# Graph attention with edge softmax, then a routed mixture-of-experts feed-forward

A Trainium2 kernel in raw Bass, and a series of changes to it. Each change is traced through the code, then its result is given.

DVE normalises the node rows into `xn`; PE transposes each tile into a PSUM bank, the scalar queue copies it to `xnT`, and PE multiplies it by `va` to give scores that land in `score_all`. Pool gathers source rows by indirect DMA, while DVE builds one-hot matrices from `node_ids` that let PE and then DVE pick the destination scores; segmented scans on DVE and an `Exp` on the scalar engine then give `alpha`. PE sums the weighted edge rows in a ring of PSUM accumulators, projects them with `W_sb`, and runs router and experts tile by tile. Buffers such as `work` and `expert_w` are shared by several stages. Each engine runs its own queue, and counted semaphores such as `consts_ready`, `xnT_done` and `score_copied` order the queues.

## The inputs

The reference program's inputs, by name, type and shape:

~~~text
x: float32 [3125, 256]
src: int32 [50000]
dst: int32 [50000]
L0_gnn_W: float32 [256, 2048]
L0_gnn_att_src: float32 [8, 256]
L0_gnn_att_dst: float32 [8, 256]
L0_gnn_bias: float32 [256]
L0_ffn_router_w: float32 [8, 256]
L0_ffn_w1: float32 [8, 256, 256]
L0_ffn_b1: float32 [8, 256]
L0_ffn_w2: float32 [8, 256, 256]
L0_ffn_b2: float32 [8, 256]
~~~

## The kernel

This version passes the check below. Parts that the changes do not touch are left out, as marked.

~~~python
from contextlib import ExitStack
import concourse.bass as bass
from concourse import mybir
F32 = mybir.dt.float32
I32 = mybir.dt.int32
U32 = mybir.dt.uint32
U8 = mybir.dt.uint8
ALU = mybir.AluOpType
ACT = mybir.ActivationFunctionType
AX_X = mybir.AxisListType.X
P = 128
BIG = 1e30
LN_EPS = 1e-5
SOFTMAX_EPS = 1e-16
NEG_SLOPE = 0.2
RSQRT_MAGIC = float(0x5F3759DF)
NEWTON_STEPS = 3
STAGE2_LINKS = 8
INV_SQRT_LINKS = 4 + 3 * NEWTON_STEPS
CHUNKS = 16
HOME = 32
UNIT = 4
SPREAD = 24
OVER = SPREAD - UNIT
SLOTS = HOME + OVER
HOMES = P // HOME
G_RING = 16
HALF = 8
A_RING = 8
GROUP = 4
ACC_RING = 4
SCORE_LAG = 2
UNROLL = 5
def gat_moe_kernel(nc, x, src, dst, W, att_src, att_dst, gnn_bias, router_w, w1, b1, w2, b2, out):
    N, D = x.shape
    E = src.shape[0]
    H, C = att_src.shape
    NX = router_w.shape[0]
    TILES = -(-N // P)
    FULL = N // P
    LAST = N - FULL * P
    EC = E // CHUNKS
    BLK = P - 3
    KB = EC // BLK
    NB = E // BLK
    NS = TILES * HOMES
    assert EC * CHUNKS == E and KB * BLK == EC and H * CHUNKS == P and D == 2 * P
    assert D == 2 * P and C == D and NB % G_RING == 0 and TILES % UNROLL == 0 and KB % UNROLL == 0
    assert TILES % 2 == 1 and HOMES == ACC_RING and NS <= P and SLOTS * H <= 512 and HOME == 32
    BANK = 512 // (UNIT * H)
    MAX_PLACE = (ACC_RING - 1) * 2 * BANK + HOME // UNIT - 1
    assert MAX_PLACE < 128 and UNIT == 4 and BANK == 16
    ROW = D + H
    node_table = nc.dram_tensor("node_table", [TILES * P, ROW], F32).ap()
    edge_rows = nc.dram_tensor("edge_rows", [CHUNKS, KB, P, D], F32).ap()
    agg_table = nc.dram_tensor("agg_table", [TILES, P, 2 * H * P], F32).ap()
    with ExitStack() as ctx:
        def sb(name, shape, dt=F32):
            return ctx.enter_context(nc.sbuf_tensor(name, shape, dt))
        def sem(name):
            return ctx.enter_context(nc.semaphore(name))
        x_all = sb("x_all", [P, TILES, D])
        W_sb = sb("W_sb", [P, 2, H * C])
        expert_w = sb("expert_w", [P, 2, NX * 2 * D])
        w1_sb = expert_w[:, 0, :].rearrange("p (e k n) -> p e k n", e=NX, k=2)
        w2_sb = expert_w[:, 1, :].rearrange("p (e k n) -> p e k n", e=NX, k=2)
        lo_hot = expert_w[0:BLK, 0, 0:HALF * P].rearrange("p (c n) -> p c n", n=P)
        lo_hotT = [expert_w[:, 0, (1 + j) * HALF * P:(1 + j) * HALF * P + HALF * BLK] for j in range(2)]
        hi_picked = expert_w[0:BLK, 1, 0:HALF * TILES * H].rearrange("p (c n) -> p c n", c=HALF)
        hi_hot = expert_w[0:BLK, 1, 2048:2048 + HALF * TILES].rearrange("p (c n) -> p c n", c=HALF)
        stage1 = expert_w[:, :, :].rearrange("p a n -> p (a n)")
        xn = stage1[:, 0:TILES * D].rearrange("p (t d) -> p t d", d=D)
        reach_junk, first_home_bc, last_home_bc = (stage1[:, TILES * D + n * NB:TILES * D + (n + 1) * NB] for n in range(3))
        alpha = sb("alpha", [BLK, NB, H])
        dst_f = sb("dst_f", [BLK, NB])
        dst_rel = sb("dst_rel", [BLK, NB])
        src_k = sb("src_k", [P, KB, CHUNKS], I32)
        dst_k = sb("dst_k", [BLK, KB + 1, CHUNKS], I32)
        dst_lo = sb("dst_lo", [BLK, KB + 1, CHUNKS])
        dst_hi = sb("dst_hi", [BLK, KB + 1, CHUNKS])
        dst_far = dst_f
        node_ids = sb("node_ids", [P, TILES * P])
        ident = sb("ident", [P, P])
        first_i = sb("first_i", [1, NB], I32)
        last_i = sb("last_i", [1, NB], I32)
        place = sb("place", [1, NB], I32)
        places = sb("places", [1, NB], U8)
        home = sb("home", [1, NB], I32)
        home_f = sb("home_f", [1, NB])
        extras = sb("extras", [1, NB], I32)
        extra_before = sb("extra_before", [1, NB + 1], I32)
        span_f = sb("span_f", [1, NB // GROUP])
        far_f = sb("far_f", [1, 2, NB // G_RING])
        far = sb("far", [1, NB // G_RING], I32)
        step_cols = sb("step_cols", [P, 4])
        steps_to = sb("steps_to", [1, P], I32)
        ones_row = sb("ones_row", [1, P])
        bias_bc = sb("bias_bc", [P, D])
        router_sb = sb("router_sb", [P, 2, NX])
        b1_sb = sb("b1_sb", [P, NX, 2])
        b2_sb = sb("b2_sb", [NX, D])
        va = sb("va", [P, 2, 2 * H])
        expert_ids = sb("expert_ids", [P, NX])
        home_ids = sb("home_ids", [P, 1])
        home_ids_i = sb("home_ids_i", [P, 1], I32)
        expert_ids_i = sb("expert_ids_i", [P, NX], I32)
        zeros = sb("zeros", [P, 1])
        chain_rows = sb("chain_rows", [1, 4 * P + 4])
        SC = EC + 2
        work = sb("work", [P, 5 * SC])
        edges_i = work[0:2 * CHUNKS, 0:EC].bitcast(I32)
        edges_f = work[0:2 * CHUNKS, SC:SC + EC]
        o = 3 * SC
        att_bc = work[:, o:o + 2 * H * C].rearrange("p (a n) -> p a n", a=2)
        o += 2 * H * C
        att_junk = work[:, o:o + C]
        o += C
        ids_i = work[:, o:o + TILES * P // 2].bitcast(I32)
        assert o + TILES * P // 2 <= 5 * SC
        o = TILES * D
        row_tmp = stage1[0:1, o:o + NB].bitcast(I32)
        first_f = stage1[0:1, o + NB:o + 2 * NB]
        last_home_f = stage1[0:1, o + 2 * NB:o + 3 * NB]
        extra_sum = stage1[0:1, o + 3 * NB:o + 4 * NB + 1]
        extra_f = chain_rows[0:1, 0:NB]
        buf_E = work[:, 0:EC]
        buf_keep = work[:, SC:SC + EC + 1]
        buf_reset = work[:, 2 * SC:2 * SC + EC + 1]
        buf_F = work[:, 3 * SC:3 * SC + EC]
        buf_B = work[:, 4 * SC:4 * SC + EC]
        dst_scan = work[:, 2 * SC:2 * SC + EC + 2].bitcast(I32)
        got_rows = [work[:, 3 * SC + j * HALF * ROW:3 * SC + (j + 1) * HALF * ROW].rearrange("p (s d) -> p s d", s=HALF)
                    for j in range(2)]
        o = 0
        spread = work[0:BLK, o:o + A_RING * SPREAD * H].rearrange("p (s n) -> p s n", s=A_RING)
        o += A_RING * SPREAD * H
        extra = work[0:BLK, o:o + 2 * HOME * H].rearrange("p (s n) -> p s n", s=2)
        o += 2 * HOME * H
        h_sb = [work[:, o + j * D:o + (j + 1) * D].rearrange("p (k n) -> p k n", k=2) for j in range(3)]
        assert o + 3 * D <= SC
        o = SC
        rows = work[:, o:o + G_RING * D].rearrange("p (s d) -> p s d", s=G_RING)
        o += G_RING * D
        assert o <= 3 * SC
        o = 3 * SC
        stage = [work[:, o + j * 2 * H * P:o + (j + 1) * 2 * H * P].rearrange("p (m n) -> p m n", n=P)
                 for j in range(2)]
        o += 4 * H * P
        aggt = [work[:, a:a + 2 * H * P].rearrange("p (m n) -> p m n", n=P) for a in (SC + G_RING * D, o)]
        assert SC + G_RING * D + 2 * H * P <= 3 * SC and o + 2 * H * P <= 5 * SC
        stats = sb("stats", [P, TILES, 6])
        mean = sb("mean", [P, TILES])
# ... lines 153 to 178 left out
        banks = ctx.enter_context(nc.psum_tensor("banks", [P, 8, 512], F32))
# ... lines 180 to 230 left out
        def _(sp):
            sp.dma_start(edges_i[0:CHUNKS, :], src.rearrange("(c j) -> c j", c=CHUNKS)).then_inc(in_edges, 16)
            sp.dma_start(edges_i[CHUNKS:, :], scan_dst).then_inc(in_edges, 16)
            for row, at in ((first_i, 0), (last_i, BLK - 1)):
                sp.dma_start(row[:, :], dst.rearrange("(a b j) -> a b j", a=1, j=BLK)[:, :, at],
# ... lines 236 to 250 left out
            for h in range(H):
                r = h * CHUNKS
                sp.dma_start(dst_scan[r:r + CHUNKS, 1:EC + 1], scan_dst).then_inc(in_scan, 16)
                sp.dma_start(dst_scan[r + 1:r + CHUNKS, 0:1], scan_dst[0:CHUNKS - 1, EC - 1:EC],
                             allow_slow_non_contiguous=True).then_inc(in_scan, 16)
                sp.dma_start(dst_scan[r:r + CHUNKS - 1, EC + 1:EC + 2], scan_dst[1:CHUNKS, 0:1],
                             allow_slow_non_contiguous=True).then_inc(in_scan, 16)
            with sp.Fori(0, TILES // UNROLL) as i:
                sp.wait_ge(xn_ready, i * UNROLL + UNROLL)
                sp.dma_start(node_table[:, 0:D].rearrange("(t p) d -> p t d", p=P)[:, bass.ds(i * UNROLL, UNROLL), :],
                             xn[:, bass.ds(i * UNROLL, UNROLL), :]).then_inc(xn_stored, 16)
            sp.wait_ge(score_copied, TILES)
            sp.dma_start(node_table[:, D:].rearrange("(t p) h -> p t h", p=P), score_all[:, :, 0:H]).then_inc(tables_stored, 16)
            with sp.Fori(0, KB) as k:
                for j in range(2):
                    sp.wait_ge(got[j], k * (16 * HALF) + 16 * HALF)
                    sp.dma_start(edge_rows.rearrange("c k p d -> k p c d")[bass.ds(k, 1), :, j * HALF:(j + 1) * HALF, :]
                                 .rearrange("k p c d -> (k p) c d"), got_rows[j][:, :, 0:D]).then_inc(rows_stored[j], 16)
            for j in range(2):
                sp.wait_ge(rows_stored[j], 16 * KB)
            sp.wait_ge(scans_done, 1)
            blocks = edge_rows.rearrange("c k p d -> p (c k) d")
# ... lines 273 to 283 left out
            def load_agg(j, n):
                sp.wait_ge(stage_out[j], (n + 1) * 16)
                sp.dma_start(aggt[j].rearrange("p m n -> p (m n)"),
                             agg_table[bass.ds(n * 2 + j, 1), :, :].rearrange("t p n -> (t p) n")).then_inc(agg_in[j], 16)
            def store_out(j, n):
                sp.wait_ge(y_free, (n * 2 + (j + 1)) * NX + 3)
                sp.dma_start(out[bass.ds((n * 2 + j) * P, P), :], res[j][:, :]).then_inc(out_stored[j], 16)
# ... lines 291 to 308 left out
        def _(pool):
            count = [0]
            def link(ins):
                count[0] += 1
                ins.then_inc(pool_chain, 1)
                pool.wait_ge(pool_chain, count[0])
            pool.memset(x_all[:, FULL, :], 0.0).then_inc(x_pad, 1)
            pool.memset(dst_scan[:, 0:1], -1).then_inc(scan_pad, 1)
            pool.memset(dst_scan[:, EC + 1:EC + 2], -1).then_inc(scan_pad, 1)
            link(pool.memset(ident[:, :], 0.0))
            pool.affine_select(out=ident[:, :], in_=ident[:, :], compare_op=ALU.not_equal, fill=1.0, base=0,
                               pattern=[[-1, P]], channel_multiplier=1).then_inc(consts_ready, 1)
            link(pool.iota(expert_ids_i[:, :], pattern=[[1, NX]], base=0, channel_multiplier=0))
            pool.tensor_copy(expert_ids[:, :], expert_ids_i[:, :]).then_inc(consts_ready, 1)
            link(pool.iota(home_ids_i[:, :], pattern=[[0, 1]], base=0, channel_multiplier=1))
            pool.tensor_copy(home_ids[:, :], home_ids_i[:, :]).then_inc(consts_ready, 1)
            HALF_IDS = TILES * P // 2
            for n in range(2):
                link(pool.iota(ids_i[:, 0:HALF_IDS], pattern=[[1, HALF_IDS]], base=n * HALF_IDS, channel_multiplier=0))
                link(pool.tensor_copy(node_ids[:, n * HALF_IDS:(n + 1) * HALF_IDS], ids_i[:, 0:HALF_IDS]))
            pool.sem_inc(consts_ready, 1)
            pool.wait_ge(idx_ready, 1)
            pool.wait_ge(tables_stored, 16)
            pool.wait_ge(xn_stored, 16 * (TILES // UNROLL))
            pool.wait_ge(va_ready, 1)
            with pool.Fori(0, KB) as k:
                for j in range(2):
                    pool.wait_ge(rows_stored[j], k * 16)
                    pool.wait_ge(got_used[j], k)
                    pool.tensor_copy(idx_stage[j][:, :].unsqueeze(1), src_k[:, bass.ds(k, 1), j * HALF:(j + 1) * HALF])\
                        .then_inc(idx_staged, 1)
                    pool.wait_ge(idx_staged, k * 2 + (j + 1))
                    pool.sem_inc(pool_mark, 1)
                    for c in range(HALF):
                        pool.indirect_dma_start(got_rows[j][:, c, :], None, node_table,
                                                bass.IndirectOffsetOnAxis(idx_stage[j][:, c:c + 1], 0)).then_inc(got[j], 16)
            pool.wait_ge(in_small, 16 * 6)
            with pool.Fori(0, TILES) as t:
                pool.tensor_tensor(x_all[:, bass.ds(t, 1), :], x_all[:, bass.ds(t, 1), :], bias_bc[:, :].unsqueeze(1), ALU.add)\
                    .then_inc(bias_added, 1)
            pool.wait_ge(alpha_ready, KB)
            pool.sem_inc(spread_ready, A_RING)
            def alphas(b, blocks, width):
                return alpha[:, bass.ds(b, blocks), :].unsqueeze(2).to_broadcast([BLK, blocks, width, H])
            def spread_blocks(b, slot, blocks, blocks_done):
                at = pool.value_load(home[0:1, bass.ds(b + (blocks - 1), 1)], min_val=0, max_val=NS - 1)
# ... lines 355 to 367 left out
                pool.tensor_tensor(
                    spread[:, slot:slot + blocks, :].rearrange("p s (d h) -> p s d h", h=H),
                    hot[:, slot:slot + blocks, :].unsqueeze(3).to_broadcast([BLK, blocks, SPREAD, H]),
                    alphas(b, blocks, SPREAD), ALU.mult).then_inc(spread_ready, blocks)
                return at
            with pool.Fori(0, NB // G_RING) as i:
# ... lines 374 to 378 left out
                with pool.Else():
                    for slot in range(G_RING):
# ... lines 381 to 384 left out
                        with pool.If(more > 0):
                            with pool.Fori(0, more) as d:
# ... lines 387 to 390 left out
                                pool.tensor_tensor(
                                    extra_hot, node_ids[0:BLK, bass.ds(to * HOME, HOME)].unsqueeze(1),
                                    dst_far[:, bass.ds(b, 1)].unsqueeze(2).to_broadcast([BLK, 1, HOME]),
                                    ALU.subtract).then_inc(extra_diff_ready, 1)
                                pool.wait_ge(extra_diff_ready, n + 1)
                                pool.sem_inc(pool_mark, 1)
                                pool.tensor_single_scalar(extra_hot, extra_hot, 0.0, op=ALU.is_equal)\
                                    .then_inc(extra_hot_ready, 1)
                                pool.wait_ge(extra_hot_ready, n + 1)
                                pool.wait_ge(acc_free, at + d + 1)
                                pool.wait_ge(acc_free2, at + d + 1)
                                pool.tensor_tensor(
                                    extra[:, bass.ds(n % 2, 1), :].rearrange("p o (d h) -> p o d h", h=H),
                                    extra_hot.unsqueeze(3).to_broadcast([BLK, 1, HOME, H]),
                                    alphas(b, 1, HOME), ALU.mult).then_inc(extra_ready, 1)
        @block.tensor
        def _(pe):
            pe.wait_ge(consts_ready, 2)
            pe.wait_ge(edges_ready, 1)
            for k in range(KB):
                m = pe.transpose(bank[k // 16][0:BLK, (k % 16) * 32:(k % 16) * 32 + 32],
                                 edges_f[:, k * BLK:(k + 1) * BLK], ident[0:32, 0:32])
            m.then_inc(edgesT_done, 1)
            pe.wait_ge(home_row_ready, 1)
            for to, row in ((0, first_f), (1, home_f), (7, last_home_f)):
                m = pe.matmul(bank[to][:, 0:NB], ones_row[0:1, :], row[0:1, :], start=True, stop=True)
            m.then_inc(home_bc_done, 1)
            for n in range(TILES + SCORE_LAG):
                if n < TILES:
                    pe.wait_ge(xn_ready, n + 1)
                    if n >= UNROLL:
                        pe.wait_ge(score_copied, n + 1 - UNROLL)
                    pe.transpose(bank[2 + n % UNROLL][:, 0:P], xn[:, n, 0:P], ident[:, :])
                    pe.transpose(bank[2 + n % UNROLL][:, P:D], xn[:, n, P:D], ident[:, :]).then_inc(xnT_done, 1)
                s = n - SCORE_LAG
                if s == 0:
                    pe.wait_ge(va_ready, 1)
                if s >= 0:
                    pe.wait_ge(xnT_ready, s + 1)
                    for k in range(2):
                        m = pe.matmul(bank[2 + s % UNROLL][:, D:D + 2 * H], xnT[s % UNROLL][:, k * P:(k + 1) * P], va[:, k, :],
                                      start=(k == 0), stop=(k == 1))
                    m.then_inc(score_done, 1)
            pe.wait_ge(step_cols_ready, 1)
            pe.transpose(bank[1][0:1, 0:P], step_cols[:, 0:1], ident[:, :]).then_inc(step_row_done, 1)
            pe.wait_ge(steps_ready, 1)
            pe.wait_ge(score_copied, TILES)
            def turn_lo(j, n):
                pe.wait_ge(lo_ready, n + 1)
                pe.wait_ge(loT_ready, n)
                for c in range(HALF):
                    m = pe.transpose(bank[c // 4][:, (c % 4) * P:(c % 4) * P + BLK], lo_hot[:, c, :], ident[0:BLK, 0:BLK])
                m.then_inc(loT_done, 1)
            def pick_lo(j, n):
                pe.wait_ge(loT_ready, n + 1)
                pe.wait_ge(hi_read, n)
                for c in range(HALF):
                    m = pe.matmul(bank[2 + c // 2][0:BLK, (c % 2) * TILES * H:(c % 2 + 1) * TILES * H],
                                  lo_hotT[j][:, c * BLK:(c + 1) * BLK], score_all[:, :, H:2 * H], start=True, stop=True)
                m.then_inc(hi_done, 1)
            for j in range(2):
                turn_lo(j, j)
                pick_lo(j, j)
            with pe.Fori(0, KB) as k:
                for j in range(2):
                    turn_lo(j, k * 2 + (j + 2))
                    pick_lo(j, k * 2 + (j + 2))
                pe.wait_ge(edge_ready, k + 1)
                pe.wait_ge(edge_copied, k)
                pe.transpose(bank[7][:, 0:BLK], edge_e[:, :], ident[0:BLK, 0:BLK]).then_inc(edgeT_done, 1)
            for n in range(4):
                pe.wait_ge(col_ready, n + 1)
                pe.transpose(bank[0][0:1, 0:P], cols[:, 0:1], ident[:, :])
                pe.transpose(bank[0][0:1, P:2 * P], cols[:, 1:2], ident[:, :]).then_inc(row_done, 1)
                pe.wait_ge(row_ready, n + 1)
                pe.transpose(bank[1][:, 0:1], chain_rows[0:1, 3 * P + 1 + n % 2:4 * P + 1 + n % 2],
                             ident[0:1, 0:1]).then_inc(col_done, 1)
            for k in range(KB):
                if k % (KB // UNROLL) == 0:
                    pe.wait_ge(alpha_scan, k // (KB // UNROLL) + 1)
                if k >= 4:
                    pe.wait_ge(alpha_ready, k - 3)
                pe.transpose(bank[4 + k % 4][0:BLK, 0:P], buf_E[:, k * BLK:(k + 1) * BLK], ident[:, :])\
                    .then_inc(alphaT_done, 1)
            pe.wait_ge(alpha_ready, KB)
            pe.sem_inc(block_done, G_RING - 1)
            pe.sem_inc(extra_free, 2)
            def add_block(at, slot):
                for k in range(2):
                    m = pe.matmul(units[:, bass.ds(at + k * BANK, SPREAD // UNIT), :],
                                  rows[0:BLK, slot, k * P:(k + 1) * P],
                                  spread[:, slot % A_RING, :].rearrange("p (q n) -> p q n", n=UNIT * H),
                                  start=False, stop=True, skip_group_check=True)
                    m.then_inc(progress if k else block_done, 1)
# ... lines 485 to 520 left out
            def project(j, n):
                pe.wait_ge(agg_in[j], (n + 1) * 16)
                for k in range(2):
                    for h in range(H):
                        m = pe.matmul(bank[0][:, 0:C], aggt[j][:, k * H + h, :], W_sb[:, k, h * C:(h + 1) * C],
                                      start=(k == 0 and h == 0), stop=(k == 1 and h == H - 1))
                m.then_inc(proj_done, 1)
            def turn_tn(j, t):
                pe.wait_ge(tn_ready, t + 1)
                for k in range(2):
                    m = pe.transpose(bank[1][:, k * P:(k + 1) * P], tn[j][:, k * P:(k + 1) * P], ident[:, :])
                m.then_inc(tr_done, 1)
            def router(j, t):
                pe.wait_ge(tT_ready, t + 1)
                for k in range(2):
                    m = pe.matmul(bank[1][:, D:D + NX], tT[j][:, k, :], router_sb[:, k, :], start=(k == 0), stop=(k == 1))
                m.then_inc(logit_done, 1)
            def turn_comb(j, t):
                pe.wait_ge(comb_ready, t + 1)
                pe.transpose(bank[1][0:NX, 384:384 + P], comb[j][:, :], ident[:, :]).then_inc(combT_done, 1)
            def bias_mix(t):
                pe.wait_ge(combT_ready, t + 1)
                pe.matmul(bank[1][:, 0:D], combT[:, :], b2_sb[:, :], start=True, stop=True).then_inc(b2_done, 1)
            def up(j, e):
                for f in range(2):
                    for k in range(2):
                        m = pe.matmul(h_bank[e % 3][:, f * P:(f + 1) * P], w1_sb[:, e, k, f * P:(f + 1) * P],
                                      tT[j][:, k, :], start=(k == 0), stop=(k == 1))
                m.then_inc(hT_done, 1)
            def down(j, e, t):
                pe.wait_ge(h_ready, t * NX + (e + 1))
                pe.wait_ge(y_free, t * NX + ((2, 3, 1)[e] if e < 3 else e + 1))
                for f in range(2):
                    m = pe.matmul(y_bank[e % 3][:, 0:D], h_sb[e % 3][:, f, :], w2_sb[:, e, f, :],
                                  start=(f == 0), stop=(f == 1))
                m.then_inc(y_done, 1)
            def tile(j, n, ahead):
                t = n * 2 + j
                if ahead:
                    project(1 - j, n + j)
                for e in range(NX):
                    if ahead and e == 3:
                        turn_tn(1 - j, t + 1)
                    if e + 2 < NX:
                        up(j, e + 2)
                    if ahead and e == 3:
                        router(1 - j, t + 1)
                    down(j, e, t)
                    if ahead and e == NX - 2:
                        up(1 - j, 0)
                        turn_comb(1 - j, t + 1)
                if ahead:
                    bias_mix(t + 1)
                    up(1 - j, 1)
            project(0, 0)
            turn_tn(0, 0)
            router(0, 0)
            turn_comb(0, 0)
            bias_mix(0)
            pe.wait_ge(in_weights, 16 * 2 * NX)
            pe.wait_ge(acc_free, NS + ACC_RING)
            pe.wait_ge(acc_free2, NS + ACC_RING)
            up(0, 0)
            up(0, 1)
            with pe.Fori(0, TILES // 2) as i:
                tile(0, i, True)
                tile(1, i, True)
            tile(0, TILES // 2, False)
        @block.scalar
        def _(act):
            for n in range(TILES + SCORE_LAG):
                if n < TILES:
                    act.wait_ge(xnT_done, n + 1)
                    act.copy(xnT[n % UNROLL][:, :], bank[2 + n % UNROLL][:, 0:D]).then_inc(xnT_ready, 1)
                s = n - SCORE_LAG
                if s >= 0:
                    act.wait_ge(score_done, s + 1)
                    act.copy(score_all[:, s, :], bank[2 + s % UNROLL][:, D:D + 2 * H]).then_inc(score_copied, 1)
            def copy_lo(j, n):
                act.wait_ge(loT_done, n + 1)
                for q in range(2):
                    c = act.copy(lo_hotT[j][:, q * 4 * BLK:(q + 1) * 4 * BLK].rearrange("p (c n) -> p c n", c=4),
                                 bank[q].rearrange("p (c n) -> p c n", c=4)[:, :, 0:BLK])
                c.then_inc(loT_ready, 1)
            for j in range(2):
                copy_lo(j, j)
            with act.Fori(0, KB) as k:
                for j in range(2):
                    copy_lo(j, k * 2 + (j + 2))
                act.wait_ge(edgeT_done, k + 1)
                act.copy(buf_E[:, bass.ds(k * BLK, BLK)], bank[7][:, 0:BLK]).then_inc(edge_copied, 1)
            act.wait_ge(exp_in, 1)
            act.activation(buf_E[:, :], buf_E[:, :], ACT.Exp).then_inc(exp_out, 1)
            alpha_v = alpha[:, :, :].rearrange("p (c k) h -> p k h c", k=KB)
            for k in range(KB):
                act.wait_ge(alphaT_done, k + 1)
                act.copy(alpha_v[:, k, :, :], bank[4 + k % 4][0:BLK, 0:P].rearrange("p (h c) -> p h c", h=H))\
                    .then_inc(alpha_ready, 1)
            act.wait_ge(acc_free, ACC_RING)
            act.wait_ge(carry_zero, 1)
            def tile_out(j, n):
                for v in range(HOMES):
                    at = (n * 2 + j) * HOMES + v
                    last = act.value_load(steps_to[0:1, bass.ds(at, 1)], min_val=0, max_val=2 * NB + NS)
                    act.wait_ge(progress, last)
                    act.copy(carry[:, v % 2, :, 0:OVER, :], sums[:, v, :, HOME:SLOTS, :]).then_inc(carried, 1)
                    act.wait_ge(summed, at + 1)
                    act.copy(bank[2 * v][:, 0:SLOTS * H], zeros[:, 0:1].to_broadcast([P, SLOTS * H])).then_inc(acc_free, 1)
                act.dma_start(agg_table[bass.ds(n * 2 + j, 1), :, :].rearrange("t p n -> (t p) n"),
                              stage[j].rearrange("p m n -> p (m n)")).then_inc(stage_out[j], 16)
# ... lines 631 to 635 left out
            def turn(j, t):
                act.wait_ge(tr_done, t + 1)
                act.copy(tT[j][:, :, :], bank[1][:, 0:D].rearrange("p (k n) -> p k n", k=2)).then_inc(tT_ready, 1)
            def route(j, t):
                act.wait_ge(shift_ready, t + 1)
                act.activation(small[j][:, 8:8 + NX], bank[1][:, D:D + NX], ACT.Exp, bias=small[j][:, 0:1],
                               accum_out=small[j][:, 1:2]).then_inc(exp_ready, 1)
            def mix(t):
                act.wait_ge(combT_done, t + 1)
                act.copy(combT[:, :], bank[1][0:NX, 384:384 + P]).then_inc(combT_ready, 1)
            def gelus(e, t):
                act.wait_ge(hT_done, t * NX + (e + 1))
                for f in range(2):
                    g = act.activation(h_sb[e % 3][:, f, :], h_bank[e % 3][:, f * P:(f + 1) * P], ACT.Gelu,
                                       bias=b1_sb[:, e, f:f + 1])
                g.then_inc(h_ready, 1)
            def tile(j, n, ahead):
                t = n * 2 + j
                for e in range(NX):
                    gelus(e, t)
                    if ahead and e == 3:
                        turn(1 - j, t + 1)
                    if ahead and e == 4:
                        route(1 - j, t + 1)
                if ahead:
                    mix(t + 1)
# ... lines 662 to 669 left out
        def _(dve):
            count = [0]
            def link(ins):
                count[0] += 1
                ins.then_inc(dve_chain, 1)
                dve.wait_ge(dve_chain, count[0])
            link(dve.memset(zeros[:, :], 0.0))
            def inv_sqrt(chained, y, var, t, half_v):
                chained(dve.tensor_scalar(half_v, var, LN_EPS, None, ALU.add))
                chained(dve.tensor_single_scalar(t.bitcast(I32), half_v.bitcast(I32), 1, op=ALU.arith_shift_right))
                chained(dve.tensor_scalar(y.bitcast(I32), t.bitcast(I32), -1.0, RSQRT_MAGIC, ALU.mult, ALU.add))
                chained(dve.tensor_scalar(half_v, half_v, -0.5, None, ALU.mult))
                for _ in range(NEWTON_STEPS):
                    chained(dve.tensor_tensor(t, y, y, ALU.mult))
                    chained(dve.tensor_tensor(t, t, half_v, ALU.mult))
                    chained(dve.scalar_tensor_tensor(y, t, 1.5, y, ALU.add, ALU.mult))
# ... lines 686 to 734 left out
            with dve.Fori(0, TILES // UNROLL) as i:
                for j in range(UNROLL):
                    dve.bn_stats(stats[:, bass.ds(i * UNROLL + j, 1), :].rearrange("p t s -> p (t s)"),
                                 x_all[:, bass.ds(i * UNROLL + j, 1), :].rearrange("p t d -> p (t d)")).then_inc(dve_chain, 1)
            count[0] += TILES
            dve.wait_ge(dve_chain, count[0])
# ... lines 741 to 758 left out
            with dve.Fori(0, TILES // UNROLL) as i:
                for j in range(UNROLL):
                    t = i * UNROLL + j
                    dve.tensor_scalar(xn[:, bass.ds(t, 1), :], x_all[:, bass.ds(t, 1), :], mean[:, bass.ds(t, 1)],
                                      rstd[:, bass.ds(t, 1)], ALU.subtract, ALU.mult).then_inc(xn_ready, 1)
            dve.wait_ge(consts_ready, 3)
            dve.wait_ge(home_bc_done, 1)
            link(dve.scalar_tensor_tensor(dst_rel[:, :], bank[0][0:BLK, 0:NB], -1.0, dst_f[:, :], ALU.mult, ALU.add))
            link(dve.tensor_scalar(reach_junk[0:BLK, :], dst_rel[:, :], float(SPREAD), None, ALU.is_ge))
            link(dve.scalar_tensor_tensor(dst_far[:, :], dst_f[:, :], 1.0, reach_junk[0:BLK, :], ALU.add, ALU.mult))
            link(dve.tensor_scalar(dst_far[:, :], dst_far[:, :], 1.0, None, ALU.subtract))
            link(dve.tensor_copy(first_home_bc, bank[1][:, 0:NB]))
            link(dve.tensor_copy(last_home_bc, bank[7][:, 0:NB]))
            link(dve.tensor_scalar(reach_junk, first_home_bc, home_ids[:, 0:1], None, ALU.is_le))
            link(dve.tensor_reduce(step_cols[:, 0:1], reach_junk, AX_X, ALU.add))
            link(dve.scalar_tensor_tensor(reach_junk, last_home_bc, home_ids[:, 0:1], first_home_bc, ALU.min, ALU.subtract))
            link(dve.tensor_scalar(reach_junk, reach_junk, 1.0, 0.0, ALU.add, ALU.max))
            link(dve.tensor_reduce(step_cols[:, 1:2], reach_junk, AX_X, ALU.add))
            link(dve.tensor_tensor(step_cols[:, 0:1], step_cols[:, 0:1], step_cols[:, 1:2], ALU.add))
            dve.sem_inc(step_cols_ready, 1)
            dve.wait_ge(step_row_done, 1)
            dve.tensor_copy(steps_to[:, :], bank[1][0:1, 0:P]).then_inc(steps_ready, 1)
            dve.wait_ge(in_scan, 16 * 3 * H)
            link(dve.tensor_tensor(cols[:, 2:4], dst_scan[:, 0:2], dst_scan[:, EC:EC + 2], ALU.is_equal))
            link(dve.tensor_scalar(cols[:, 4:6], cols[:, 2:4], 1.0, BIG, ALU.subtract, ALU.mult))
            dve.wait_ge(xn_stored, 16 * (TILES // UNROLL))
            dve.wait_ge(xnT_done, TILES)
            dve.wait_ge(consts_ready, 4)
            def one_hot_lo(k, j, n):
                dve.wait_ge(loT_done, n)
                dve.tensor_tensor(lo_hot[:, :, :], node_ids[0:BLK, 0:P].unsqueeze(1).to_broadcast([BLK, HALF, P]),
                                  dst_lo[:, bass.ds(k, 1), j * HALF:(j + 1) * HALF].rearrange("p o c -> p (o c)")
                                  .unsqueeze(2).to_broadcast([BLK, HALF, P]), ALU.is_equal).then_inc(lo_ready, 1)
            def pick_hi(k, j, l):
                l(dve.tensor_tensor(hi_hot[:, :, :], node_ids[0:BLK, 0:TILES].unsqueeze(1).to_broadcast([BLK, HALF, TILES]),
                                    dst_hi[:, bass.ds(k, 1), j * HALF:(j + 1) * HALF].rearrange("p o c -> p (o c)")
                                    .unsqueeze(2).to_broadcast([BLK, HALF, TILES]), ALU.is_equal))
                dve.wait_ge(hi_done, k * 2 + (j + 1))
                for q in range(HALF // 2):
                    m = dve.tensor_tensor(
                        hi_picked[:, 2 * q:2 * q + 2, :].rearrange("p c (t h) -> p c t h", h=H),
                        bank[2 + q][0:BLK, 0:2 * TILES * H].rearrange("p (c t h) -> p c t h", c=2, h=H),
                        hi_hot[:, 2 * q:2 * q + 2, :].unsqueeze(3).to_broadcast([BLK, 2, TILES, H]), ALU.mult)
                m.then_inc(hi_read, 1)
                dve.wait_ge(hi_read, k * 2 + (j + 1))
                l(dve.tensor_reduce(score_d[j][:, :, :], hi_picked[:, :, :].rearrange("p c (t h) -> p c h t", h=H),
                                    AX_X, ALU.add))
            def edge_score(k, j, l):
                dve.wait_ge(got[j], k * (16 * HALF) + 16 * HALF)
                dve.tensor_tensor(edge_z[:, :, :], got_rows[j][0:BLK, :, D:ROW], score_d[j][:, :, :], ALU.add)\
                    .then_inc(got_used[j], 1)
                dve.wait_ge(got_used[j], k + 1)
                if j == 0:
                    dve.wait_ge(edgeT_done, k)
                l(dve.scalar_tensor_tensor(
                    edge_e[:, :].rearrange("p (h c) -> p c h", h=H)[:, j * HALF:(j + 1) * HALF, :], edge_z[:, :, :],
                    NEG_SLOPE, edge_z[:, :, :], ALU.mult, ALU.max))
# ... lines 816 to 821 left out
                def link_k(ins):
                    at[0] += 1
                    ins.then_inc(dve_chain, 1)
                    dve.wait_ge(dve_chain, k * STAGE2_LINKS + (base + at[0]))
# ... lines 826 to 839 left out
            link(dve.tensor_scalar(buf_reset[:, EC:EC + 1], buf_keep[:, EC:EC + 1], 1.0, BIG, ALU.subtract, ALU.mult))
            dve.wait_ge(edge_copied, KB)
            for j in range(2):
                dve.wait_ge(rows_stored[j], 16 * KB)
            turn = [0]
            def chained_scan(res_v, data0, data1, all_keep, op0, op1, init, back):
# ... lines 846 to 868 left out
            link(dve.tensor_tensor(buf_F, buf_F, buf_B, ALU.max))
            dve.tensor_tensor(buf_E, buf_E, buf_F, ALU.subtract).then_inc(exp_in, 1)
            dve.wait_ge(exp_out, 1)
            chained_scan(buf_F, buf_keep[:, 0:EC], buf_E, cols[:, 2:3], ALU.mult, ALU.add, 0.0, False)
# ... lines 873 to 876 left out
            for n in range(UNROLL):
                piece = slice(n * (EC // UNROLL), (n + 1) * (EC // UNROLL))
                link(dve.reciprocal(buf_F[:, piece], buf_F[:, piece]))
                dve.tensor_tensor(buf_E[:, piece], buf_E[:, piece], buf_F[:, piece], ALU.mult).then_inc(alpha_scan, 1)
            dve.memset(ring1[:, 0:4 * HOME * H], 0.0).then_inc(carry_zero, 1)
            for r in range(ACC_RING):
                if r == 2:
                    dve.wait_ge(alpha_ready, KB)
                dve.memset(bank[2 * r][:, :], 0.0).then_inc(acc_free, 1)
                dve.memset(bank[2 * r + 1][:, :], 0.0).then_inc(acc_free2, 1)
            def tile_sums(j, n):
                dve.wait_ge(stage_out[j], n * 16)
                for v in range(HOMES):
                    dve.wait_ge(carried, (n * 2 + j) * HOMES + (v + 1))
                    dve.tensor_tensor(stage[j].rearrange("p (k h) n -> p k n h", k=2)[:, :, v * HOME:(v + 1) * HOME, :],
                                      sums[:, v, :, 0:HOME, :], carry[:, (v + 1) % 2, :, :, :], ALU.add).then_inc(summed, 1)
                    dve.wait_ge(summed, (n * 2 + j) * HOMES + (v + 1))
                    dve.memset(bank[2 * v + 1][:, 0:SLOTS * H], 0.0).then_inc(acc_free2, 1)
# ... lines 895 to 904 left out
            def linker(t, at):
                k = [at]
                def link_t(ins, nop_after=False):
                    k[0] += 1
                    ins.then_inc(dve_chain, 1)
                    dve.wait_ge(dve_chain, t * per_tile + (start + k[0]))
                    if nop_after:
                        dve.sem_inc(dve_mark, 1)
                link_t.count = k
                return link_t
            def normalise(j, t):
                l = linker(t, 0)
                s = small[j]
                dve.wait_ge(proj_done, t + 1)
                l(dve.scalar_tensor_tensor(y1[j][:, :].unsqueeze(1), bank[0][:, 0:D].unsqueeze(1), 1.0 / H,
                                           x_all[:, bass.ds(t, 1), :], ALU.mult, ALU.add))
                l(dve.bn_stats(s[:, 40:46], y1[j][:, :]), True)
                l(dve.bn_aggr(s[:, 46:48], s[:, 40:46]))
                inv_sqrt(l, s[:, 48:49], s[:, 47:48], s[:, 66:67], s[:, 67:68])
                dve.tensor_scalar(tn[j][:, :], y1[j][:, :], s[:, 46:47], s[:, 48:49], ALU.subtract, ALU.mult)\
                    .then_inc(tn_ready, 1)
                assert l.count[0] == head_links
# ... lines 927 to 946 left out
            def begin(j, t, n):
                l = linker(t, head_links + route_links)
                dve.wait_ge(out_stored[j], n * 16)
                l(dve.tensor_tensor(res[j][:, :], y1[j][:, :], tn[j][:, :], ALU.add))
                dve.wait_ge(b2_done, t + 1)
                l(dve.tensor_tensor(res[j][:, :], res[j][:, :], bank[1][:, 0:D], ALU.add))
            def mix(j, t, e):
                dve.wait_ge(y_done, t * NX + (e + 1))
                dve.scalar_tensor_tensor(res[j][:, :], y_bank[e % 3][:, 0:D], comb[j][:, e:e + 1], res[j][:, :],
                                         ALU.mult, ALU.add).then_inc(y_free, 1)
                if e < NX - 1:
                    dve.wait_ge(y_free, t * NX + (e + 4))
            def tile(j, n, ahead):
                t = n * 2 + j
                if ahead:
                    normalise(1 - j, t + 1)
                for e in range(NX):
                    mix(j, t, e)
                    if ahead and e == 2:
                        route(1 - j, t + 1)
                if ahead:
                    begin(1 - j, t + 1, n + j)
# ... lines 969 to 975 left out
_INS = ['x', 'src', 'dst', 'L0_gnn_W', 'L0_gnn_att_src', 'L0_gnn_att_dst', 'L0_gnn_bias', 'L0_ffn_router_w',
        'L0_ffn_w1', 'L0_ffn_b1', 'L0_ffn_w2', 'L0_ffn_b2']
def kernel(**inputs):
# ... lines 979 to 984 left out
    for name in _INS:
        a = _np.ascontiguousarray(inputs[name])
        arrays[f"in_{name}"] = a
        args.append(nc.dram_tensor(f"in_{name}", a.shape, _mybir.dt.from_np(a.dtype), kind="ExternalInput").ap())
    args.append(nc.dram_tensor("out_0", inputs['x'].shape, _mybir.dt.float32, kind="ExternalOutput").ap())
# ... lines 990 to 993 left out
~~~

## The check

Each version is built for the chip and then run in the instruction-level simulator with its race detector on. The run must end, and the outputs must be finite and agree with the reference within bounds. A version can fail by a data race (a PSUM bank conflict among them), a semaphore race, a deadlock, NaN or inf, wrong values, a read of memory that it has not written, or a refusal by the build. The simulator fills memory that was never written with NaN and refuses most reads of bytes that still belong to an earlier tile.

## Change 1, to the kernel above

~~~diff
--- before.py
+++ after.py
@@ -29,7 +29,6 @@
 A_RING = 8
 GROUP = 4
 ACC_RING = 4
-SCORE_LAG = 2
 UNROLL = 5
 def gat_moe_kernel(nc, x, src, dst, W, att_src, att_dst, gnn_bias, router_w, w1, b1, w2, b2, out):
     N, D = x.shape
@@ -326,7 +325,6 @@
             for n in range(2):
                 link(pool.iota(ids_i[:, 0:HALF_IDS], pattern=[[1, HALF_IDS]], base=n * HALF_IDS, channel_multiplier=0))
                 link(pool.tensor_copy(node_ids[:, n * HALF_IDS:(n + 1) * HALF_IDS], ids_i[:, 0:HALF_IDS]))
-            pool.sem_inc(consts_ready, 1)
             pool.wait_ge(idx_ready, 1)
             pool.wait_ge(tables_stored, 16)
             pool.wait_ge(xn_stored, 16 * (TILES // UNROLL))
@@ -415,20 +413,20 @@
             for to, row in ((0, first_f), (1, home_f), (7, last_home_f)):
                 m = pe.matmul(bank[to][:, 0:NB], ones_row[0:1, :], row[0:1, :], start=True, stop=True)
             m.then_inc(home_bc_done, 1)
-            for n in range(TILES + SCORE_LAG):
-                if n < TILES:
+            for i in range(TILES // UNROLL):
+                for j in range(UNROLL):
+                    n = i * UNROLL + j
                     pe.wait_ge(xn_ready, n + 1)
-                    if n >= UNROLL:
+                    if i:
                         pe.wait_ge(score_copied, n + 1 - UNROLL)
-                    pe.transpose(bank[2 + n % UNROLL][:, 0:P], xn[:, n, 0:P], ident[:, :])
-                    pe.transpose(bank[2 + n % UNROLL][:, P:D], xn[:, n, P:D], ident[:, :]).then_inc(xnT_done, 1)
-                s = n - SCORE_LAG
-                if s == 0:
+                    pe.transpose(bank[2 + j][:, 0:P], xn[:, n, 0:P], ident[:, :])
+                    pe.transpose(bank[2 + j][:, P:D], xn[:, n, P:D], ident[:, :]).then_inc(xnT_done, 1)
+                if i == 0:
                     pe.wait_ge(va_ready, 1)
-                if s >= 0:
-                    pe.wait_ge(xnT_ready, s + 1)
+                for j in range(UNROLL):
+                    pe.wait_ge(xnT_ready, i * UNROLL + (j + 1))
                     for k in range(2):
-                        m = pe.matmul(bank[2 + s % UNROLL][:, D:D + 2 * H], xnT[s % UNROLL][:, k * P:(k + 1) * P], va[:, k, :],
+                        m = pe.matmul(bank[2 + j][:, D:D + 2 * H], xnT[j][:, k * P:(k + 1) * P], va[:, k, :],
                                       start=(k == 0), stop=(k == 1))
                     m.then_inc(score_done, 1)
             pe.wait_ge(step_cols_ready, 1)
@@ -588,14 +586,14 @@
             tile(0, TILES // 2, False)
         @block.scalar
         def _(act):
-            for n in range(TILES + SCORE_LAG):
-                if n < TILES:
-                    act.wait_ge(xnT_done, n + 1)
-                    act.copy(xnT[n % UNROLL][:, :], bank[2 + n % UNROLL][:, 0:D]).then_inc(xnT_ready, 1)
-                s = n - SCORE_LAG
-                if s >= 0:
-                    act.wait_ge(score_done, s + 1)
-                    act.copy(score_all[:, s, :], bank[2 + s % UNROLL][:, D:D + 2 * H]).then_inc(score_copied, 1)
+            with act.Fori(0, TILES // UNROLL) as i:
+                for j in range(UNROLL):
+                    act.wait_ge(xnT_done, i * UNROLL + (j + 1))
+                    act.copy(xnT[j][:, :], bank[2 + j][:, 0:D]).then_inc(xnT_ready, 1)
+                for j in range(UNROLL):
+                    act.wait_ge(score_done, i * UNROLL + (j + 1))
+                    act.copy(score_all[:, bass.ds(i * UNROLL + j, 1), :], bank[2 + j][:, D:D + 2 * H].unsqueeze(1))\
+                        .then_inc(score_copied, 1)
             def copy_lo(j, n):
                 act.wait_ge(loT_done, n + 1)
                 for q in range(2):
@@ -783,7 +781,6 @@
             link(dve.tensor_scalar(cols[:, 4:6], cols[:, 2:4], 1.0, BIG, ALU.subtract, ALU.mult))
             dve.wait_ge(xn_stored, 16 * (TILES // UNROLL))
             dve.wait_ge(xnT_done, TILES)
-            dve.wait_ge(consts_ready, 4)
             def one_hot_lo(k, j, n):
                 dve.wait_ge(loT_done, n)
                 dve.tensor_tensor(lo_hot[:, :, :], node_ids[0:BLK, 0:P].unsqueeze(1).to_broadcast([BLK, HALF, P]),
~~~

The score stage on the PE and scalar queues is rewritten in groups of `UNROLL` tiles instead of a lag of `SCORE_LAG`, and the last `consts_ready` increment and the wait for 4 are removed. Two things are to be checked: whether Pool's writes of `node_ids` are ordered before `one_hot_lo` reads them, and whether the grouped waits on `xnT_ready`, `score_done` and `score_copied` can all be met.

Pool's three `then_inc(consts_ready, 1)` sit on the `ident` select, the `expert_ids` copy and the `home_ids` copy. The two `node_ids` copies come later and raise `pool_chain`, on which `link` makes Pool itself wait. So `dve.wait_ge(consts_ready, 3)` reaches only through the `home_ids` copy. The waits from there to `one_hot_lo`, DVE's own `link` waits aside, take their counts from PE (`home_bc_done`, `step_row_done`, `xnT_done`) and SP (`in_scan`, `xn_stored`); PE itself waits for `consts_ready` 2.

The first `one_hot_lo` can wait for no more than `loT_done` 0, since PE's first `loT_done` follows `lo_ready` 1, and it reads `node_ids[0:BLK, 0:P]`, inside the first copy's `HALF_IDS` columns. The Trainium skill's architecture page says that engines synchronise only through semaphores, so this read is unordered against Pool's write: a data race.

In group i, PE raises `xnT_done` to 5i + 5, ACT answers with `xnT_ready` 5i + 5, and scores and their copies follow. Group i's transposes ask for `score_copied` 5i at most, which ACT's trip i − 1 supplies. These waits close; the race on `node_ids` remains.

Verdict: it fails with a data race.

Result: the version failed with a data race.

~~~text
RaceCondition: Single-core race (core 0)
READ(node_ids) without proper synchronization with prior op WRITE(node_ids) which is Pool instruction #16, but this READ is only synchronized with Pool instructions through #14.
Prior Instruction I-301 :  PL TensorCopy wait:S[pool_chain]>=4 out=[dt.float32@node_ids_set:[[3200, 128], [1, 1600]]] in=[dt.int32@work_set+13733:[[15635, 128], [1, 1600]]]  update:S[pool_chain]++1
Current Instruction I-6224 : DVE TensorTensor wait:S[loT_done]>=0 out=[dt.float32@expert_w_set:[[8192, 125], [1, 1024]]] in=[dt.float32@node_ids_set:[[3200, 125], [0, 8], [1, 128]], dt.float32@dst_lo_set:[[416, 125], [1, 8], [0, 128]]] op=AluOpType.is_equal  update:S[lo_ready]++1
~~~

## Change 2, to the kernel above

~~~diff
--- before.py
+++ after.py
@@ -588,14 +588,14 @@
             tile(0, TILES // 2, False)
         @block.scalar
         def _(act):
-            for n in range(TILES + SCORE_LAG):
-                if n < TILES:
-                    act.wait_ge(xnT_done, n + 1)
-                    act.copy(xnT[n % UNROLL][:, :], bank[2 + n % UNROLL][:, 0:D]).then_inc(xnT_ready, 1)
-                s = n - SCORE_LAG
-                if s >= 0:
-                    act.wait_ge(score_done, s + 1)
-                    act.copy(score_all[:, s, :], bank[2 + s % UNROLL][:, D:D + 2 * H]).then_inc(score_copied, 1)
+            with act.Fori(0, TILES // UNROLL) as i:
+                for j in range(UNROLL):
+                    act.wait_ge(xnT_done, i * UNROLL + (j + 1))
+                    act.copy(xnT[j][:, :], bank[2 + j][:, 0:D]).then_inc(xnT_ready, 1)
+                for j in range(UNROLL):
+                    act.wait_ge(score_done, i * UNROLL + (j + 1))
+                    act.copy(score_all[:, bass.ds(i * UNROLL + j, 1), :], bank[2 + j][:, D:D + 2 * H].unsqueeze(1))\
+                        .then_inc(score_copied, 1)
             def copy_lo(j, n):
                 act.wait_ge(loT_done, n + 1)
                 for q in range(2):
~~~

The scalar queue's score loop becomes a `Fori` that copies five `xnT` tiles and then five scores, while the PE queue keeps its lag of `SCORE_LAG` tiles. Two things are to be checked: whether the waits of the two differently ordered queues on `xnT_done`, `xnT_ready`, `score_done` and `score_copied` can always be met, and whether each `xnT[j]` is overwritten only after its score matmuls have read it.

At step n PE transposes tile n, then issues the scores of tile n − 2. Transposes from tile 5 on need `score_copied` n − 4; scores of tile s need `xnT_ready` s + 1. Before tile 5, PE passes transposes 0 to 4 and scores 0 to 2 on `xnT_ready` 3, with `va_ready` awaited at its old point. ACT therefore makes five `xnT` copies and three score copies. `score_copied` 3 admits transposes 5 to 7, and `xnT_ready` 5 admits scores 3 and 4 between them, so trip 0 ends.

Trip i then starts with `xnT_done` 5i + 3 and `score_done` 5i. Its first three copies release scores 5i to 5i + 2 and transposes 5i + 3 and 5i + 4, which need at most `score_copied` 5i. The rest follows trip 0's counts plus 5i, so no wait circles.

Both matmuls of a tile read `xnT[j]`, and the second raises `score_done`. Trip i + 1 rewrites the slot after ACT has waited for `score_done` 5i + 5. The tensor-engine page of the Trainium skill states that matmuls complete in program order, so every read has finished.

Verdict: it passes the check.

Result: the version passed the check.

## Change 3, on top of change 2

~~~diff
--- before.py
+++ after.py
@@ -29,7 +29,6 @@
 A_RING = 8
 GROUP = 4
 ACC_RING = 4
-SCORE_LAG = 2
 UNROLL = 5
 def gat_moe_kernel(nc, x, src, dst, W, att_src, att_dst, gnn_bias, router_w, w1, b1, w2, b2, out):
     N, D = x.shape
@@ -415,20 +414,20 @@
             for to, row in ((0, first_f), (1, home_f), (7, last_home_f)):
                 m = pe.matmul(bank[to][:, 0:NB], ones_row[0:1, :], row[0:1, :], start=True, stop=True)
             m.then_inc(home_bc_done, 1)
-            for n in range(TILES + SCORE_LAG):
-                if n < TILES:
+            for i in range(TILES // UNROLL):
+                for j in range(UNROLL):
+                    n = i * UNROLL + j
                     pe.wait_ge(xn_ready, n + 1)
-                    if n >= UNROLL:
+                    if i:
                         pe.wait_ge(score_copied, n + 1 - UNROLL)
-                    pe.transpose(bank[2 + n % UNROLL][:, 0:P], xn[:, n, 0:P], ident[:, :])
-                    pe.transpose(bank[2 + n % UNROLL][:, P:D], xn[:, n, P:D], ident[:, :]).then_inc(xnT_done, 1)
-                s = n - SCORE_LAG
-                if s == 0:
+                    pe.transpose(bank[2 + j][:, 0:P], xn[:, n, 0:P], ident[:, :])
+                    pe.transpose(bank[2 + j][:, P:D], xn[:, n, P:D], ident[:, :]).then_inc(xnT_done, 1)
+                if i == 0:
                     pe.wait_ge(va_ready, 1)
-                if s >= 0:
-                    pe.wait_ge(xnT_ready, s + 1)
+                for j in range(UNROLL):
+                    pe.wait_ge(xnT_ready, i * UNROLL + (j + 1))
                     for k in range(2):
-                        m = pe.matmul(bank[2 + s % UNROLL][:, D:D + 2 * H], xnT[s % UNROLL][:, k * P:(k + 1) * P], va[:, k, :],
+                        m = pe.matmul(bank[2 + j][:, D:D + 2 * H], xnT[j][:, k * P:(k + 1) * P], va[:, k, :],
                                       start=(k == 0), stop=(k == 1))
                     m.then_inc(score_done, 1)
             pe.wait_ge(step_cols_ready, 1)
~~~

The PE queue's score loop now issues `UNROLL` tiles' transposes and then their score matmuls, in place of the lag of `SCORE_LAG` tiles. Two things are to be checked: whether the transposes of a later group write `bank[2 + j]` only after its previous scores have been copied out, and whether the PE and scalar queues' waits, `va_ready` included, can be met in the new order.

Tile n = 5i + j puts its transposes in columns 0 to 255 of `bank[2 + j]` and its scores in columns 256 to 271. For i ≥ 1, PE first waits for `score_copied` n + 1 − `UNROLL`, that is 5(i − 1) + j + 1. ACT copies scores in tile order, so this count means that the previous tile's copy out of the same bank has completed. That tile's `xnT` copy is older, since its score matmuls waited for `xnT_ready`. Each bank is free when it is rewritten.

Group i raises `xnT_done` to 5i + 5. ACT's trip i makes five copies, PE's matmuls raise `score_done` to 5i + 5, and ACT raises `score_copied` to 5i + 5, the most that group i + 1 asks for. Trip i + 1 rewrites `xnT[j]` only after that `score_done`.

The version it starts from reaches the `va_ready` wait after `xn_ready` 3 with no score issued; here it comes after `xn_ready` 5, still with no score issued. DVE's `xn` loop body holds no wait, so counts 4 and 5 follow without PE. Every wait can be met.

Verdict: it passes the check.

Result: the version passed the check.
